# A change to a kernel

A Trainium2 kernel in raw Bass. Each change is traced through the code before it is run; then its result is given, and at the end why.

## The reference

~~~python
import numpy as np
import jax
import jax.numpy as jnp
def _softmax(x, axis=-1):
    return jax.nn.softmax(x, axis=axis)
def _gelu(x):
    return jax.nn.gelu(x, approximate=True)
def _silu(x):
    return jax.nn.silu(x)
def _sigmoid(x):
    return jax.nn.sigmoid(x)
def _layernorm(x, axis=-1, eps=1e-05):
    m = jnp.mean(x, axis=axis, keepdims=True)
    v = jnp.var(x, axis=axis, keepdims=True)
    return (x - m) / jnp.sqrt(v + eps)
def _scatter_add(tgt, idx, src, axis=0):
    return tgt.at[idx].add(src)
def _segment_sum(src, seg, n):
    return jax.ops.segment_sum(src, seg, n)
kernel_name = 'mk_adj_resnorm_d2_adj_r2_981c21'
def setup_inputs(seed: int=0):
    np.random.seed(seed)
    _w = jnp.asarray
    def _rec_inputs():
        import jax
        import jax.numpy as jnp
        _gk = jax.random.key(seed)
        x = -0.0002928 + 1 * jax.random.normal(jax.random.fold_in(_gk, 1), (4096, 256), jnp.float32)
        _a = jax.random.bernoulli(jax.random.fold_in(_gk, 2), 0.00195312, (4096, 4096))
        _a = jnp.logical_or(_a, jnp.eye(4096, dtype=bool))
        _af = _a.astype(jnp.float32)
        _af = _af * jax.random.uniform(jax.random.fold_in(_gk, 3), (4096, 4096), jnp.float32, 0.05, 1)
        adj = _af
        return (x, adj)
    x, adj = _rec_inputs()
    def _L0_gnn_setup():
        import jax, jax.numpy as jnp
        import numpy as np
        N_NODES = 4096
        DIM = 256
        key = jax.random.key(seed)
        k1, k2, k3, k4 = jax.random.split(key, 4)
        x = jax.random.normal(k1, (N_NODES, DIM), dtype=jnp.float32)
        adj = jax.random.uniform(k2, (N_NODES, N_NODES), dtype=jnp.float32)
        bound = 1.0 / np.sqrt(DIM)
        W = jax.random.uniform(k3, (DIM, DIM), minval=-bound, maxval=bound, dtype=jnp.float32)
        b = jax.random.uniform(k4, (DIM,), minval=-bound, maxval=bound, dtype=jnp.float32)
        return {'x': x, 'adj': adj, 'W': W, 'b': b}
    _L0_gnn_all = _L0_gnn_setup()
    _L0_gnn_in = {k: v for k, v in _L0_gnn_all.items() if k in ('W', 'b')}
    del _L0_gnn_all
    def _L1_gnn_setup():
        import jax, jax.numpy as jnp
        import numpy as np
        N = 4096
        D = 256
        key = jax.random.key(seed)
        ks = jax.random.split(key, 6)
        s = 1.0 / np.sqrt(D)
        return {'x': jax.random.normal(ks[0], (N, D), jnp.float32), 'spatial_encoding': jax.random.normal(ks[1], (N, N), jnp.float32), 'edge_encoding': jax.random.normal(ks[2], (N, N), jnp.float32), 'Wq': jax.random.normal(ks[3], (D, D), jnp.float32) * s, 'bq': jnp.zeros((D,), jnp.float32), 'Wk': jax.random.normal(ks[4], (D, D), jnp.float32) * s, 'bk': jnp.zeros((D,), jnp.float32), 'Wv': jax.random.normal(ks[5], (D, D), jnp.float32) * s, 'bv': jnp.zeros((D,), jnp.float32)}
    _L1_gnn_all = _L1_gnn_setup()
    _L1_gnn_in = {k: v for k, v in _L1_gnn_all.items() if k in ('Wq', 'bq', 'Wk', 'bk', 'Wv', 'bv')}
    del _L1_gnn_all
    return {'x': x, 'adj': adj, 'L0_gnn_W': _L0_gnn_in['W'], 'L0_gnn_b': _L0_gnn_in['b'], 'L1_gnn_Wq': _L1_gnn_in['Wq'], 'L1_gnn_bq': _L1_gnn_in['bq'], 'L1_gnn_Wk': _L1_gnn_in['Wk'], 'L1_gnn_bk': _L1_gnn_in['bk'], 'L1_gnn_Wv': _L1_gnn_in['Wv'], 'L1_gnn_bv': _L1_gnn_in['bv']}
def reference(x, adj, L0_gnn_W, L0_gnn_b, L1_gnn_Wq, L1_gnn_bq, L1_gnn_Wk, L1_gnn_bk, L1_gnn_Wv, L1_gnn_bv):
    import jax
    import jax.numpy as jnp
    def _L0_gnn_ref(x, adj, W, b):
        import jax, jax.numpy as jnp
        import numpy as np
        N_NODES = 4096
        DIM = 256
        agg = jnp.matmul(adj, x)
        out = jnp.matmul(agg, W.T) + b
        return jax.nn.relu(out)
    def _L1_gnn_ref(x, spatial_encoding, edge_encoding, Wq, bq, Wk, bk, Wv, bv):
        import jax, jax.numpy as jnp
        import numpy as np
        N = 4096
        D = 256
        q = x @ Wq.T + bq
        k = x @ Wk.T + bk
        v = x @ Wv.T + bv
        scale = 1.0 / jnp.sqrt(jnp.asarray(q.shape[-1], q.dtype))
        a = q @ k.T * scale + spatial_encoding + edge_encoding
        attn = jax.nn.softmax(a, axis=-1)
        return attn @ v
    x = _layernorm(x + _L0_gnn_ref(x, adj, L0_gnn_W, L0_gnn_b), axis=-1)
    x = _layernorm(x + _L1_gnn_ref(x, adj, adj, L1_gnn_Wq, L1_gnn_bq, L1_gnn_Wk, L1_gnn_bk, L1_gnn_Wv, L1_gnn_bv), axis=-1)
    return x
_drawn_inputs = setup_inputs
def setup_inputs(seed=0):
    import zlib
    import numpy as np
    out = dict(_drawn_inputs(seed))
    spreads = {'L1_gnn_bq': (0.0, 0.8), 'L1_gnn_bk': (0.0, 0.8), 'L1_gnn_bv': (0.0, 0.1)}
    factors = {}
    for name, (base, spread) in spreads.items():
        noise = np.random.default_rng([zlib.crc32(name.encode()), seed]).standard_normal(out[name].shape)
        drawn = base * np.exp(spread * noise) if base else spread * noise
        out[name] = jnp.asarray(drawn.astype(out[name].dtype))
    for name, factor in factors.items():
        out[name] = (out[name] * factor).astype(out[name].dtype)
    return out
~~~

## The kernel

This version passes the check below. Parts that the changes do not touch are left out, as marked.

~~~python
import concourse.bass as bass
from concourse import mybir
from contextlib import ExitStack
N, D, P = 4096, 256, 128
TILES = N // P
HALVES = D // P
BANK = 512
GROUPS = N // BANK
GT = BANK // P
AC = 4
ACW = N // AC
JA = ACW // P
SC = 4
SCW = N // SC
HC = N // BANK
S = 32
QUADS = P // S
QW = N // QUADS
PC = 4
CT = TILES // PC
EPS = 1e-5
HI, LO = 0, 1
RSQRT_MAGIC = 0x5F3759DF
NEWTON_STEPS = 3
F32 = mybir.dt.float32
F32R = mybir.dt.float32r
I32 = mybir.dt.int32
ALU = mybir.AluOpType
ACT = mybir.ActivationFunctionType
AX_X = mybir.AxisListType.X
def two_layers(nc, xT, x, adjT, adj, w0T, wqT, wkT, wvT, b0, bq, bk, bv, eye, out):
    q_dram = nc.dram_tensor("q_scratch", (TILES, P, 2, HALVES, P), F32, kind="Internal").ap()
    x1_dram = nc.dram_tensor("x1_scratch", (TILES, P, D), F32, kind="Internal").ap()
    x1b_dram = nc.dram_tensor("x1_bv_scratch", (TILES, P, D), F32, kind="Internal").ap()
    base = (nc.sbuf_base + 63) // 64 * 64
    KB = 1024
    R_RHS, R_K, R_SPLIT, R_Q, R_WORK, R_SMALL = (base + k * KB for k in (0, 64, 128, 144, 148, 196))
    def at(name, shape, dt, offset):
        return nc.alloc_sbuf_tensor_at(name, shape, dt, offset=offset)
    rhs_split = at("rhs_split", [P, TILES, 2, D], F32R, R_RHS)
# ... lines 41 to 50 left out
    q_stage = at("q_stage", [P, 2, 2, HALVES, BANK], F32R, R_WORK + 8 * KB)
    w_split = at("w_split", [P, 3, 2, HALVES, D], F32R, R_WORK + 24 * KB)
    b0_all = at("b0_all", [P, D], F32, R_WORK + 36 * KB)
    bv_all = at("bv_all", [P, D], F32, R_WORK + 37 * KB)
    x1b = at("x1b", [P, 2, D], F32, R_WORK + 38 * KB)
    scores = at("scores", [P, N], F32, R_WORK)
    dealt = at("dealt", [P, QUADS, QW], F32, R_WORK + 16 * KB)
# ... lines 58 to 60 left out
    def little(name, shape, dt=F32):
        words = 1
        for n in shape[1:]:
            words *= n
        t = at(name, shape, dt, small[0])
        small[0] += (4 * words + 31) // 32 * 32
# ... lines 67 to 80 stand in the diff
    row_max = little("row_max", [P, 1])
    neg_max = little("neg_max", [P, 2, 1])
    row_sum_of = little("row_sum_of", [P, 2, SC])
    row_sum = little("row_sum", [P, 1])
    inv_sum = little("inv_sum", [P, 2, 1])
    with ExitStack() as ctx:
        def psum(name):
            return ctx.enter_context(nc.psum_tensor(name, [P, BANK], F32))
        def sem(name):
            return ctx.enter_context(nc.semaphore(name))
        s_pair = [ctx.enter_context(nc.psum_tensor(f"s_pair{i}", [P, 2, BANK], F32)) for i in range(2)]
        s_bank = [s_pair[i // 2][:, i % 2, :] for i in range(4)]
        t_bank = [psum(f"t_bank{i}") for i in range(2)]
        o_bank = [psum(f"o_bank{i}") for i in range(2)]
        w0_loaded = sem("w0_loaded")
        w_loaded = sem("w_loaded")
        const_loaded = sem("const_loaded")
# ... lines 98 to 110 left out
        a_ready = sem("a_ready")
        a_used = sem("a_used")
        agg_read = sem("agg_read")
# ... lines 114 to 120 stand in the diff
        g_loaded = [sem(f"g_loaded{i}") for i in range(2)]
        g_transposed = sem("g_transposed")
        g_hi = sem("g_hi")
# ... lines 124 to 129 stand in the diff
        q_loaded = [sem(f"q_loaded{i}") for i in range(2)]
        adj_loaded = [sem(f"adj_loaded{i}") for i in range(2)]
        p_dealt = [sem(f"p_dealt{i}") for i in range(QUADS)]
# ... lines 133 to 137 left out
        p_ready = sem("p_ready")
        pT_raw = sem("pT_raw")
        pT_hi = sem("pT_hi")
        pT_ready = sem("pT_ready")
        pv_done = sem("pv_done")
        sum_found = sem("sum_found")
# ... lines 144 to 150 stand in the diff
        ln_eps = sem("ln_eps")
# ... lines 152 to 157 stand in the diff
            engine.sem_inc(held[name], 1)
        block = ctx.enter_context(nc.Block())
        def by_quadrant(bank):
            return bank.rearrange("p (a n) -> p a n", a=QUADS)
        def k_nodes(i, slot, part, half):
            return (k_split[:, part, half, :].rearrange("p (a n) -> p a n", a=QUADS)
                    [:, :, bass.ds((2 * i + slot) * P, P)])
        @block.sync
        def _(sp):
            sp.dma_start(w_raw[:, 0], w0T).then_inc(w0_loaded, 16)
            def load_x0(i, slot, again):
                if again:
                    sp.wait_ge(x0_split, 2 * i + slot - 1)
                sp.dma_start(x0_raw[:, slot], xT[2 * i + slot]).then_inc(x0_loaded[slot], 16)
            load_x0(0, 0, False)
            load_x0(0, 1, False)
            for n, w in enumerate((wqT, wkT, wvT)):
                sp.dma_start(w_raw[:, n + 1], w).then_inc(w_loaded, 16)
            sp.dma_start(b0_all[:, :], b0.partition_broadcast(P)).then_inc(const_loaded, 16)
            sp.dma_start(bv_all[:, :], bv.partition_broadcast(P)).then_inc(const_loaded, 16)
            sp.dma_start(bq_raw[:, :], bq).then_inc(const_loaded, 16)
            sp.dma_start(bk_col[:, :], bk).then_inc(const_loaded, 16)
            sp.dma_start(ident[:, :], eye).then_inc(const_loaded, 16)
            for c in range(AC):
                sp.dma_start(a_raw[:, c], adjT[0][:, c]).then_inc(a_loaded[c], 16)
            for slot in range(2):
                sp.dma_start(resid[:, slot], x[slot]).then_inc(x_loaded[slot], 16)
            with sp.Fori(1, GROUPS // 2) as i:
                for slot in range(2):
                    load_x0(i, slot, True)
            def load_a(t):
                for c in range(AC):
                    sp.wait_ge(a_ready, AC * (t - 1) + c + 1)
                    sp.dma_start(a_raw[:, c], adjT[t][:, c]).then_inc(a_loaded[c], 16)
            load_a(1)
            with sp.Fori(1, TILES // 2) as i:
                for slot in range(2):
                    load_a(2 * i + slot)
                    sp.wait_ge(x_added, 2 * i + slot - 1)
                    sp.dma_start(resid[:, slot], x[2 * i + slot]).then_inc(x_loaded[slot], 16)
            sp.wait_ge(a_ready, AC * TILES)
            def load_group(i, slot, again):
                g = 2 * i + slot
                if again:
                    sp.wait_ge(g_transposed, HALVES * (g - 1))
                for s in range(2):
                    sp.wait_ge(x1_stored[s], 16 * GT // 2 * (g + 1))
# ... lines 205 to 211 left out
            def load_adj(t, c):
                sp.dma_start(adj_ring[:, c % 2], adj[t][:, bass.ds(c * SCW, SCW)]).then_inc(adj_loaded[c % 2], 16)
            load_adj(0, 0)
            load_adj(0, 1)
            for slot in range(2):
                sp.wait_ge(q_stored[slot], 16 * GT)
            for slot in range(2):
                sp.dma_start(q_tile[:, slot].bitcast(F32), q_dram[slot]).then_inc(q_loaded[slot], 16)
            sp.wait_ge(x_added, TILES)
            for slot in range(2):
                sp.wait_ge(x1b_stored[slot], 16 * TILES // 2)
            for slot in range(2):
                sp.dma_start(resid[:, slot], x1b_dram[slot]).then_inc(x1b_loaded[slot], 16)
                sp.wait_ge(q_stored[slot], 16 * GT * GROUPS // 2)
            def feed(i, slot, before, last):
                t = 2 * i + slot
                for c in (2, 3):
                    sp.wait_ge(s_ready, SC * t + c - 1)
                    load_adj(t, c)
                if not last:
                    if before >= 1:
                        sp.wait_ge(s_product, SC * t)
                        sp.dma_start(q_tile[:, 1 - slot].bitcast(F32), q_dram[t + 1]
                                     ).then_inc(q_loaded[1 - slot], 16)
                    for c in (0, 1):
                        sp.wait_ge(s_ready, SC * t + c + 3)
                        load_adj(t + 1, c)
                if before >= 2:
                    sp.wait_ge(o_read, t - 1)
                    sp.dma_start(resid[:, slot], x1b_dram[t]).then_inc(x1b_loaded[slot], 16)
                for a in range(QUADS):
# ... lines 243 to 251 stand in the diff
                feed(i, 0, 2, False)
                feed(i, 1, 2, False)
# ... lines 254 to 256 left out
        def _(pe):
# ... lines 258 to 285 left out
            def aggregate(t, slot, again):
                if again:
                    pe.wait_ge(agg_read, t - 1)
                for c in range(AC):
                    pe.wait_ge(a_ready, AC * t + c + 1)
                    for j in range(JA):
# ... lines 292 to 295 left out
                        done = pe.matmul(o_bank[slot][:, D:2 * D], a_split[:, slot, c, LO, cols],
                                         rhs_split[:, jt, HI, :], start=False, stop=(jt == TILES - 1))
                    done.then_inc(a_used, 1)
            aggregate(0, 0, False)
            aggregate(1, 1, False)
            with pe.Fori(1, TILES // 2) as i:
                aggregate(2 * i, 0, True)
                aggregate(2 * i + 1, 1, True)
            result_bank = s_bank + [o[:, :] for o in o_bank]
            pe.wait_ge(const_loaded, 80)
            pe.wait_ge(w_ready, 3)
            def transpose_group(i, slot, again):
                g = 2 * i + slot
                pe.wait_ge(g_loaded[slot], 16 * (i + 1))
                for h in range(HALVES):
                    if again:
                        pe.wait_ge(g_split, HALVES * (g - 1) + h + 1)
                    for k in range(GT):
# ... lines 314 to 316 left out
            def project_columns(i, slot, which, again):
                g = 2 * i + slot
                for half in range(HALVES):
                    r = 2 * which + half
                    if again:
                        pe.wait_ge(qkv_ready, 6 * (g - 1) + r + 1)
# ... lines 323 to 332 left out
            def project_v(i, slot, again):
                g = 2 * i + slot
                for pair in range(2):
                    r = 4 + pair
                    if again:
                        pe.wait_ge(qkv_ready, 6 * (g - 1) + r + 1)
                    elif pair == 0:
                        pe.wait_ge(agg_read, TILES)
                    project_rows(result_bank[r], slot, pair,
                                 lambda part, h: w_split[:, 2, part, h, :]).then_inc(qkv_product, 1)
            def qkv_group(i, slot, again, last):
                g = 2 * i + slot
                pe.wait_ge(g_split, HALVES * (g + 1))
# ... lines 346 to 358 left out
            def score(i, slot, again):
                t = 2 * i + slot
                pe.wait_ge(q_loaded[slot], 16 * (i + 1))
                for c in range(SC):
                    if again or c >= 2:
                        pe.wait_ge(s_ready, SC * t + c - 1)
                    for b in range(2):
                        cols = slice((2 * c + b) * BANK, (2 * c + b + 1) * BANK)
                        for h in range(HALVES):
                            done = three_passes(s_bank[2 * (c % 2) + b],
                                                lambda part: q_tile[:, slot, part, h, :],
                                                lambda part: k_split[:, part, h, cols],
                                                h == 0, h == HALVES - 1)
                    done.then_inc(s_product, 1)
            def attend(t, slot, again):
                if again:
                    pe.wait_ge(o_read, t - 1)
                for c in range(HC):
                    pe.wait_ge(pT_ready, HC * t + c + 1)
                    for k in range(GT):
                        jt = c * GT + k
                        pe.matmul(o_bank[slot][:, :], pT_split[:, c % 4, HI, k, :], rhs_split[:, jt, :, :],
                                  start=(jt == 0), stop=False)
                        done = pe.matmul(o_bank[slot][:, D:2 * D], pT_split[:, c % 4, LO, k, :],
                                         rhs_split[:, jt, HI, :], start=False, stop=(jt == TILES - 1))
                    done.then_inc(pv_done, 1)
            pe.wait_ge(qkv_ready, 6 * (GROUPS - 1) + 4)
            score(0, 0, False)
            score(0, 1, True)
            pe.wait_ge(qkv_ready, 6 * GROUPS)
            attend(0, 0, False)
            score(1, 0, True)
            attend(1, 1, False)
            with pe.Fori(1, TILES // 2 - 1) as i:
                score(i, 1, True)
                attend(2 * i, 0, True)
                score(i + 1, 0, True)
                attend(2 * i + 1, 1, True)
            score(TILES // 2 - 1, 1, True)
            attend(TILES - 2, 0, True)
            attend(TILES - 1, 1, True)
        @block.scalar
        def _(act):
            act.wait_ge(w0_loaded, 16)
            act.activation(w0_split[:, HI], w_raw[:, 0], ACT.Copy).then_inc(w0_hi, 1)
            def y_group(i, slot, again):
# ... lines 405 to 408 left out
                act.activation(xT_split[:, slot, HI], x0_raw[:, slot], ACT.Copy).then_inc(x0_hi, 1)
            def y_rows(i, slot):
                for pair in range(2):
                    act.wait_ge(y_product, 2 * (2 * i + slot) + pair + 1)
                    act.activation(rhs_split[:, bass.ds(GT * (2 * i + slot) + 2 * pair, 2), HI, :],
                                   s_bank[2 * slot + pair].rearrange("p (k d) -> p k d", k=2),
                                   ACT.Copy).then_inc(y_hi, 1)
# ... lines 416 to 424 left out
            def a_tile(i, slot, again):
                t = 2 * i + slot
                for c in range(AC):
# ... lines 428 to 430 left out
                    act.activation(a_split[:, slot, c, HI], a_raw[:, c], ACT.Copy).then_inc(a_hi, 1)
# ... lines 432 to 434 left out
            for n in range(3):
                act.activation(w_split[:, n, HI], w_raw[:, n + 1], ACT.Copy).then_inc(w_hi, 1)
# ... lines 437 to 439 left out
            result_bank = s_bank + [o[:, :] for o in o_bank]
            def group_hi(i, slot, again):
                g = 2 * i + slot
                for h in range(HALVES):
                    act.wait_ge(g_transposed, HALVES * g + h + 1)
                    if again:
                        act.wait_ge(qkv_product, 6 * (g - 1))
                    act.activation(xT_split[:, slot, HI, h], t_bank[h][:, :], ACT.Copy).then_inc(g_hi, 1)
            def result_hi(i, slot, r, again):
                g = 2 * i + slot
                act.wait_ge(qkv_product, 6 * g + r + 1)
# ... lines 451 to 458 stand in the diff
                else:
                    act.activation(rhs_split[:, bass.ds(GT * g + 2 * (r - 4), 2), HI, :],
                                   result_bank[r].rearrange("p (k d) -> p k d", k=2),
                                   ACT.Copy).then_inc(qkv_hi, 1)
# ... lines 463 to 477 left out
            def exp(t, slot, c):
# ... lines 479 to 481 left out
                act.activation(s, s, ACT.Exp, bias=neg_max[:, slot, :], scale=2.0,
                               accum_out=row_sum_of[:, slot, c:c + 1]).then_inc(p_ready, 1)
            def pT_hi_part(t, c, again):
                act.wait_ge(pT_raw, PC * t + c // 2 + 1)
                if again or c >= 4:
                    act.wait_ge(pv_done, HC * t + c - 3)
                act.activation(pT_split[:, c % 4, HI], pT[:, c // 2 % 2, c % 2 * GT:(c % 2 + 1) * GT],
                               ACT.Copy).then_inc(pT_hi, 1)
            def step(t, slot, before, last):
                for c in range(4):
                    pT_hi_part(t, c, before >= 1)
                for c in range(SC):
                    if not last:
                        exp(t + 1, 1 - slot, c)
                    pT_hi_part(t, 4 + c, True)
# ... lines 497 to 499 left out
            step(1, 1, 1, False)
            with act.Fori(1, TILES // 2 - 1) as i:
                step(2 * i, 0, 2, False)
                step(2 * i + 1, 1, 2, False)
            step(TILES - 2, 0, 2, False)
# ... lines 505 to 533 stand in the diff
            lo_part(w0_split[:, LO], w_raw[:, 0], w0_split[:, HI]).then_inc(w0_ready, 1)
            def y_group(i, slot):
                dve.wait_ge(x0_hi, 2 * i + slot + 1)
                lo_part(xT_split[:, slot, LO], x0_raw[:, slot], xT_split[:, slot, HI]).then_inc(x0_split, 1)
            def y_rows(i, slot):
                for pair in range(2):
                    dve.wait_ge(y_hi, 2 * (2 * i + slot) + pair + 1)
                    rows = bass.ds(GT * (2 * i + slot) + 2 * pair, 2)
                    lo_part(rhs_split[:, rows, LO, :],
                            s_bank[2 * slot + pair].rearrange("p (k d) -> p k d", k=2),
                            rhs_split[:, rows, HI, :]).then_inc(y_ready, 1)
            y_group(0, 0)
            y_group(0, 1)
            with dve.Fori(1, GROUPS // 2) as i:
                y_rows(i - 1, 0)
                y_group(i, 0)
                y_rows(i - 1, 1)
                y_group(i, 1)
            y_rows(GROUPS // 2 - 1, 0)
            y_rows(GROUPS // 2 - 1, 1)
            scale = 0.5 * D ** -0.5
            dve.wait_ge(const_loaded, 80)
            dve.tensor_scalar(bq_col[:, :], bq_raw[:, :], scale, None, ALU.mult)
            dve.tensor_scalar(w_raw[:, 1], w_raw[:, 1], scale, None, ALU.mult).then_inc(wq_scaled, 1)
            def a_tile(t, slot):
                for c in range(AC):
                    dve.wait_ge(a_hi, AC * t + c + 1)
# ... lines 561 to 581 stand in the diff
                dve.wait_ge(w_hi, n + 1)
                lo_part(w_split[:, n, LO], w_raw[:, n + 1], w_split[:, n, HI]).then_inc(w_ready, 1)
# ... lines 584 to 593 left out
            result_bank = s_bank + [o[:, :] for o in o_bank]
            def group_lo(i, slot):
                g = 2 * i + slot
                for h in range(HALVES):
                    dve.wait_ge(g_hi, HALVES * g + h + 1)
                    lo_part(xT_split[:, slot, LO, h], t_bank[h][:, :], xT_split[:, slot, HI, h]).then_inc(g_split, 1)
# ... lines 600 to 611 stand in the diff
                    lo_part(rhs_split[:, rows, LO, :], result_bank[r].rearrange("p (k d) -> p k d", k=2),
                            rhs_split[:, rows, HI, :]).then_inc(qkv_ready, 1)
# ... lines 614 to 626 left out
            qkv_group(GROUPS // 2 - 1, 1, True)
            def add_adj(i, slot, c, again):
# ... lines 629 to 635 stand in the diff
                                         in1=adj_ring[:, c % 2, :],
                                         scale=1.0, scalar=-3.0e38, op0=ALU.add, op1=ALU.max,
                                         accum_out=row_max_of[:, c:c + 1]).then_inc(s_ready, 1)
            def whole_max(t, slot):
                dve.wait_ge(s_ready, SC * (t + 1))
                dve.tensor_reduce(row_max[:, :], row_max_of[:, :], AX_X, ALU.max).then_inc(max_found, 1)
                dve.wait_ge(max_found, t + 1)
                dve.tensor_scalar(neg_max[:, slot, :], row_max[:, :], -2.0, None, ALU.mult).then_inc(max_ready, 1)
            def transpose_p(t, c, again):
                if again or c >= 2:
# ... lines 646 to 652 stand in the diff
            def pT_lo(t, c):
                dve.wait_ge(pT_hi, HC * t + c + 1)
                lo_part(pT_split[:, c % 4, LO], pT[:, c // 2 % 2, c % 2 * GT:(c % 2 + 1) * GT],
                        pT_split[:, c % 4, HI]).then_inc(pT_ready, 1)
            def invert_sum(t, slot):
# ... lines 658 to 680 stand in the diff
                for c in range(PC):
                    transpose_p(t, c, before >= 1)
                    if c < 2:
                        pT_lo(t, 2 * c)
                        pT_lo(t, 2 * c + 1)
                    if c == 2:
                        invert_sum(t, slot)
                    if not last:
# ... lines 689 to 707 stand in the diff
                add_adj(0, 0, c, False)
# ... lines 709 to 731 stand in the diff
                pool.dma_start(x1b_dram[t], x1b[:, slot, :]).then_inc(x1b_stored[slot], 16)
            keep_x1(0, 0, False)
            keep_x1(0, 1, False)
            with pool.Fori(1, TILES // 2) as i:
                keep_x1(i, 0, True)
                keep_x1(i, 1, True)
            with pool.Fori(0, GROUPS // 2) as i:
                for slot in range(2):
                    g = 2 * i + slot
                    hold(pool, "gpsimd", qkv_ready, 6 * g + HALVES)
                    for k in range(GT):
# ... lines 743 to 753 stand in the diff
    import numpy as np
    import concourse.bacc as bacc
    from concourse.bass_utils import run_bass_kernel_spmd
# ... lines 757 to 762 stand in the diff
        return np.ascontiguousarray(np.asarray(w).T.reshape(HALVES, P, D).transpose(1, 0, 2))
    def column(b):
        return np.ascontiguousarray(np.asarray(b).reshape(HALVES, P).T)
    arrays = {
        "xT": np.ascontiguousarray(x.reshape(GROUPS, BANK, HALVES, P).transpose(0, 3, 2, 1)),
# ... lines 768 to 774 stand in the diff
        "wvT": features_first(L1_gnn_Wv),
        "b0": np.ascontiguousarray(L0_gnn_b),
        "bq": column(L1_gnn_bq),
        "bk": column(L1_gnn_bk),
        "bv": np.ascontiguousarray(L1_gnn_bv),
        "eye": np.eye(P, dtype=np.float32),
    }
    nc = bacc.Bacc("TRN2", target_bir_lowering=False, num_devices=1)
    args = [nc.dram_tensor(f"in_{name}", a.shape, mybir.dt.from_np(a.dtype), kind="ExternalInput").ap()
            for name, a in arrays.items()]
    out = nc.dram_tensor("out", (TILES, P, D), F32, kind="ExternalOutput").ap()
    two_layers(nc, *args, out)
    r = run_bass_kernel_spmd(nc, [{f"in_{name}": a for name, a in arrays.items()}], core_ids=[0])
    return np.ascontiguousarray(r.results[0]["out"].reshape(TILES, QUADS, S, D).transpose(1, 0, 2, 3)).reshape(N, D)
~~~

## The check

Each version is built for the chip and then run in the instruction-level simulator with its race detector on. The run must end, and the outputs must be finite and agree with the reference within bounds. A version can fail by a data race, a semaphore race, a deadlock, NaN or inf, wrong values, a read of memory that it has not written, or a refusal by the build. The simulator fills memory that was never written with NaN and refuses most reads of bytes that still belong to an earlier tile.

## Change 1, to the kernel above

~~~diff
--- before.py
+++ after.py
@@ -67,14 +67,17 @@
         return t
     ident = little("ident", [P, P])
     resid = little("resid", [P, 2, D])
-    acc = little("acc", [P, D])
+    acc = little("acc", [P, 2, D])
+    q_raw = little("q_raw", [P, HALVES, BANK])
     normed = little("normed", [P, 2, D])
     bq_raw = little("bq_raw", [P, HALVES])
     bq_col = little("bq_col", [P, HALVES])
     bk_col = little("bk_col", [P, HALVES])
     stats = little("stats", [P, 6])
-    mean_var = little("mean_var", [P, 2])
-    var_eps = little("var_eps", [P, 1])
+    mean_var = little("mean_var", [P, 2, 2])
+    var_eps = little("var_eps", [P, 2, 1])
+    half_bits = little("half_bits", [P, 1])
+    guess = little("guess", [P, 2, 1])
     newton_a = little("newton_a", [P, 1])
     rstd = little("rstd", [P, 1])
     row_max_of = little("row_max_of", [P, SC])
@@ -114,7 +117,6 @@
         agg_biased = sem("agg_biased")
         x_loaded = [sem(f"x_loaded{i}") for i in range(2)]
         x_added = sem("x_added")
-        x1_ready = sem("x1_ready")
         x1b_ready = sem("x1b_ready")
         x1_stored = [sem(f"x1_stored{i}") for i in range(2)]
         x1b_stored = [sem(f"x1b_stored{i}") for i in range(2)]
@@ -124,6 +126,7 @@
         g_split = sem("g_split")
         g_used = sem("g_used")
         qkv_product = sem("qkv_product")
+        q_biased = sem("q_biased")
         qkv_hi = sem("qkv_hi")
         qkv_ready = sem("qkv_ready")
         q_stored = [sem(f"q_stored{i}") for i in range(2)]
@@ -144,7 +147,6 @@
         sum_inverted = sem("sum_inverted")
         o_half = sem("o_half")
         o_read = sem("o_read")
-        out_ready = sem("out_ready")
         out_stored = [sem(f"out_stored{i}") for i in range(2)]
         ln_stats = sem("ln_stats")
         ln_mean = sem("ln_mean")
@@ -152,6 +154,7 @@
         ln_shifted = sem("ln_shifted")
         ln_seed = sem("ln_seed")
         ln_newton = sem("ln_newton")
+        ln_done = sem("ln_done")
         held = {name: sem(f"held_{name}") for name in ("vector", "gpsimd")}
         def hold(engine, name, semaphore, value):
             engine.wait_ge(semaphore, value)
@@ -243,9 +246,7 @@
                     if a == 0 and before >= 1:
                         sp.wait_ge(pT_raw, PC * t)
                     sp.wait_ge(p_ready, SC * t + a + 1)
-                    for q in range(QUADS):
-                        sp.dma_start(dealt[a * S:(a + 1) * S, q, :],
-                                     scores[q * S:(q + 1) * S, a * QW:(a + 1) * QW]).then_inc(p_dealt[a], 16)
+                    sp.dma_start(dealt[a * S:(a + 1) * S], scores[:, a * QW:(a + 1) * QW]).then_inc(p_dealt[a], 16)
             feed(0, 0, 0, False)
             feed(0, 1, 1, False)
             with sp.Fori(1, TILES // 2 - 1) as i:
@@ -451,8 +452,11 @@
                 if r < 2:
                     if again:
                         act.wait_ge(q_stored[slot], 16 * GT * i)
-                    act.activation(q_stage[:, slot, HI, r], result_bank[r], ACT.Identity,
-                                   bias=bq_col[:, r:r + 1]).then_inc(qkv_hi, 1)
+                    act.activation(q_raw[:, r, :].rearrange("p (w i s) -> p w s i", w=GT, s=QUADS),
+                                   result_bank[r].rearrange("p (w s i) -> p w s i", w=GT, s=QUADS),
+                                   ACT.Identity, bias=bq_col[:, r:r + 1]).then_inc(q_biased, 1)
+                    act.wait_ge(q_biased, HALVES * g + r + 1)
+                    act.activation(q_stage[:, slot, HI, r], q_raw[:, r, :], ACT.Copy).then_inc(qkv_hi, 1)
                 elif r < 4:
                     act.activation(k_nodes(i, slot, HI, r - 2), by_quadrant(result_bank[r]), ACT.Identity,
                                    bias=bk_col[:, r - 2:r - 1]).then_inc(qkv_hi, 1)
@@ -505,29 +509,20 @@
             step(TILES - 1, 1, 2, True)
         @block.vector
         def _(dve):
-            def layer_norm(n, write):
-                dve.bn_stats(stats[:, :], acc[:, :]).then_inc(ln_stats, 1)
+            def norm_stats(n, slot, again):
+                dve.bn_stats(stats[:, :], acc[:, slot, :]).then_inc(ln_stats, 1)
+                if again:
+                    dve.wait_ge(ln_done, n - 1)
                 hold(dve, "vector", ln_stats, n + 1)
-                dve.bn_aggr(mean_var[:, :], stats[:, :]).then_inc(ln_mean, 1)
+                dve.bn_aggr(mean_var[:, slot, :], stats[:, :]).then_inc(ln_mean, 1)
                 dve.wait_ge(ln_mean, n + 1)
-                dve.tensor_scalar(var_eps[:, :], mean_var[:, 1:2], EPS, None, ALU.add).then_inc(ln_eps, 1)
+                dve.tensor_scalar(var_eps[:, slot, :], mean_var[:, slot, 1:2], EPS, None, ALU.add).then_inc(ln_eps, 1)
                 dve.wait_ge(ln_eps, n + 1)
-                dve.tensor_scalar(newton_a[:, :].bitcast(I32), var_eps[:, :].bitcast(I32), 1, None,
+                dve.tensor_scalar(half_bits[:, :].bitcast(I32), var_eps[:, slot, :].bitcast(I32), 1, None,
                                   ALU.logical_shift_right).then_inc(ln_shifted, 1)
                 dve.wait_ge(ln_shifted, n + 1)
-                dve.tensor_scalar(rstd[:, :].bitcast(I32), newton_a[:, :].bitcast(I32), -1.0,
+                dve.tensor_scalar(guess[:, slot, :].bitcast(I32), half_bits[:, :].bitcast(I32), -1.0,
                                   float(RSQRT_MAGIC), ALU.mult, ALU.add).then_inc(ln_seed, 1)
-                dve.wait_ge(ln_seed, n + 1)
-                for k in range(NEWTON_STEPS):
-                    before = 3 * NEWTON_STEPS * n + 3 * k
-                    dve.scalar_tensor_tensor(out=newton_a[:, :], in0=rstd[:, :], scalar=rstd[:, :],
-                                             in1=var_eps[:, :], op0=ALU.mult, op1=ALU.mult).then_inc(ln_newton, 1)
-                    dve.wait_ge(ln_newton, before + 1)
-                    dve.tensor_scalar(newton_a[:, :], newton_a[:, :], -0.5, 1.5, ALU.mult, ALU.add).then_inc(ln_newton, 1)
-                    dve.wait_ge(ln_newton, before + 2)
-                    dve.tensor_tensor(rstd[:, :], rstd[:, :], newton_a[:, :], ALU.mult).then_inc(ln_newton, 1)
-                    dve.wait_ge(ln_newton, before + 3)
-                return dve.tensor_scalar(write, acc[:, :], mean_var[:, 0:1], rstd[:, :], ALU.subtract, ALU.mult)
             def lo_part(out, whole, hi):
                 return dve.tensor_tensor(out, whole, hi.bitcast(F32), ALU.subtract)
             dve.wait_ge(w0_hi, 1)
@@ -561,21 +556,20 @@
                     lo_part(a_split[:, slot, c, LO], a_raw[:, c], a_split[:, slot, c, HI]).then_inc(a_ready, 1)
             def first_layer(i, slot, again):
                 t = 2 * i + slot
-                if again or slot == 1:
-                    dve.wait_ge(x1_ready, t)
+                if again:
+                    dve.wait_ge(ln_done, t - 1)
                 dve.wait_ge(a_used, AC * (t + 1))
-                dve.tensor_tensor(acc[:, :], o_bank[slot][:, D:2 * D], b0_all[:, :], ALU.add).then_inc(agg_biased, 1)
+                dve.tensor_tensor(acc[:, slot, :], o_bank[slot][:, D:2 * D], b0_all[:, :], ALU.add
+                                  ).then_inc(agg_biased, 1)
                 dve.wait_ge(agg_biased, t + 1)
-                dve.tensor_tensor(acc[:, :], o_bank[slot][:, 0:D], acc[:, :], ALU.add).then_inc(agg_read, 1)
+                dve.tensor_tensor(acc[:, slot, :], o_bank[slot][:, 0:D], acc[:, slot, :], ALU.add
+                                  ).then_inc(agg_read, 1)
                 dve.wait_ge(agg_read, t + 1)
                 dve.wait_ge(x_loaded[slot], 16 * (i + 1))
-                dve.scalar_tensor_tensor(out=acc[:, :], in0=acc[:, :], scalar=0.0, in1=resid[:, slot, :],
-                                         op0=ALU.max, op1=ALU.add).then_inc(x_added, 1)
+                dve.scalar_tensor_tensor(out=acc[:, slot, :], in0=acc[:, slot, :], scalar=0.0,
+                                         in1=resid[:, slot, :], op0=ALU.max, op1=ALU.add).then_inc(x_added, 1)
                 dve.wait_ge(x_added, t + 1)
-                if again:
-                    dve.wait_ge(x1_stored[slot], 16 * i)
-                    dve.wait_ge(x1b_ready, t - 1)
-                layer_norm(t, normed[:, slot, :]).then_inc(x1_ready, 1)
+                norm_stats(t, slot, again)
             a_tile(0, 0)
             a_tile(1, 1)
             for n in range(3):
@@ -600,12 +594,12 @@
             def result_lo(i, slot, r):
                 g = 2 * i + slot
                 dve.wait_ge(qkv_hi, 6 * g + r + 1)
-                if r < 4:
-                    hi, lo, bias = (
-                        (q_stage[:, slot, HI, r], q_stage[:, slot, LO, r], bq_col[:, r:r + 1]) if r < 2 else
-                        (k_nodes(i, slot, HI, r - 2), k_nodes(i, slot, LO, r - 2), bk_col[:, r - 2:r - 1]))
-                    whole = result_bank[r] if r < 2 else by_quadrant(result_bank[r])
-                    dve.scalar_tensor_tensor(out=lo, in0=whole, scalar=bias, in1=hi.bitcast(F32),
+                if r < 2:
+                    lo_part(q_stage[:, slot, LO, r], q_raw[:, r, :], q_stage[:, slot, HI, r]).then_inc(qkv_ready, 1)
+                elif r < 4:
+                    dve.scalar_tensor_tensor(out=k_nodes(i, slot, LO, r - 2), in0=by_quadrant(result_bank[r]),
+                                             scalar=bk_col[:, r - 2:r - 1],
+                                             in1=k_nodes(i, slot, HI, r - 2).bitcast(F32),
                                              op0=ALU.add, op1=ALU.subtract).then_inc(qkv_ready, 1)
                 else:
                     rows = bass.ds(GT * g + 2 * (r - 4), 2)
@@ -629,7 +623,7 @@
                 t = 2 * i + slot
                 dve.wait_ge(adj_loaded[c % 2], 32 * t + 16 * (c // 2 + 1))
                 if again:
-                    dve.wait_ge(p_dealt[c], 16 * QUADS * t)
+                    dve.wait_ge(p_dealt[c], 16 * t)
                 hold(dve, "vector", s_product, SC * t + c + 1)
                 dve.tensor_tensor_reduce(out=scores[:, c * SCW:(c + 1) * SCW],
                                          in0=s_pair[c % 2].rearrange("p b n -> p (b n)"),
@@ -646,7 +640,7 @@
                     dve.wait_ge(pT_ready, HC * t + 2 * c - 2)
                 if c == 0:
                     for a in range(QUADS):
-                        dve.wait_ge(p_dealt[a], 16 * QUADS * (t + 1))
+                        dve.wait_ge(p_dealt[a], 16 * (t + 1))
                 dve.transpose(pT[:, c % 2].rearrange("p w (q i) -> p q w i", q=QUADS),
                               dealt[:, :, c * CT * S:(c + 1) * CT * S].rearrange("p q (w i) -> p q w i", i=S)
                               ).then_inc(pT_raw, 1)
@@ -658,23 +652,21 @@
                 dve.tensor_reduce(row_sum[:, :], row_sum_of[:, slot, :], AX_X, ALU.add).then_inc(sum_found, 1)
                 dve.wait_ge(sum_found, t + 1)
                 dve.reciprocal(inv_sum[:, slot, :], row_sum[:, :]).then_inc(sum_inverted, 1)
-            def residual(i, slot, again):
+            def residual(i, slot):
                 t = 2 * i + slot
-                if again:
-                    dve.wait_ge(out_ready, t)
                 dve.wait_ge(sum_inverted, t + 1)
+                dve.wait_ge(ln_done, TILES + t - 1)
                 dve.wait_ge(pv_done, HC * (t + 1))
                 dve.wait_ge(x1b_loaded[slot], 16 * (i + 1))
-                dve.scalar_tensor_tensor(out=acc[:, :], in0=o_bank[slot][:, D:2 * D], scalar=inv_sum[:, slot, :],
-                                         in1=resid[:, slot, :], op0=ALU.mult, op1=ALU.add).then_inc(o_half, 1)
+                dve.scalar_tensor_tensor(out=acc[:, slot, :], in0=o_bank[slot][:, D:2 * D],
+                                         scalar=inv_sum[:, slot, :], in1=resid[:, slot, :],
+                                         op0=ALU.mult, op1=ALU.add).then_inc(o_half, 1)
                 dve.wait_ge(o_half, t + 1)
-                dve.scalar_tensor_tensor(out=acc[:, :], in0=o_bank[slot][:, 0:D], scalar=inv_sum[:, slot, :],
-                                         in1=acc[:, :], op0=ALU.mult, op1=ALU.add).then_inc(o_read, 1)
+                dve.scalar_tensor_tensor(out=acc[:, slot, :], in0=o_bank[slot][:, 0:D],
+                                         scalar=inv_sum[:, slot, :], in1=acc[:, slot, :],
+                                         op0=ALU.mult, op1=ALU.add).then_inc(o_read, 1)
                 dve.wait_ge(o_read, t + 1)
-            def second_norm(i, slot, again):
-                if again:
-                    dve.wait_ge(out_stored[slot], 16 * i)
-                layer_norm(TILES + 2 * i + slot, normed[:, slot, :]).then_inc(out_ready, 1)
+                norm_stats(TILES + t, slot, True)
             def step(i, slot, before, last):
                 t = 2 * i + slot
                 behind, ahead = (i - 1 + slot, 1 - slot), (i + slot, 1 - slot)
@@ -689,19 +681,13 @@
                         add_adj(*ahead, c, True)
                 if not last:
                     whole_max(t + 1, 1 - slot)
+                pT_lo(t, 4)
                 if before >= 1:
-                    residual(*behind, before >= 2)
-                pT_lo(t, 4)
-                pT_lo(t, 5)
-                if before >= 1:
-                    second_norm(*behind, before >= 3)
-                pT_lo(t, 6)
-                pT_lo(t, 7)
+                    residual(*behind)
+                for c in range(5, HC):
+                    pT_lo(t, c)
             for slot in range(2):
                 dve.wait_ge(q_stored[slot], 16 * GT * GROUPS // 2)
-                dve.wait_ge(x1_stored[slot], 16 * TILES // 2)
-            dve.wait_ge(x1b_ready, TILES)
-            dve.wait_ge(x1_ready, TILES)
             for slot in range(2):
                 dve.wait_ge(x1b_stored[slot], 16 * TILES // 2)
             for c in range(SC):
@@ -709,23 +695,42 @@
             whole_max(0, 0)
             step(0, 0, 0, False)
             step(0, 1, 1, False)
-            step(1, 0, 2, False)
-            step(1, 1, 3, False)
-            with dve.Fori(2, TILES // 2 - 1) as i:
-                step(i, 0, 3, False)
-                step(i, 1, 3, False)
-            step(TILES // 2 - 1, 0, 3, False)
-            step(TILES // 2 - 1, 1, 3, True)
-            residual(TILES // 2 - 1, 1, True)
-            second_norm(TILES // 2 - 1, 1, True)
+            with dve.Fori(1, TILES // 2 - 1) as i:
+                step(i, 0, 2, False)
+                step(i, 1, 2, False)
+            step(TILES // 2 - 1, 0, 2, False)
+            step(TILES // 2 - 1, 1, 2, True)
+            residual(TILES // 2 - 1, 1)
         @block.gpsimd
         def _(pool):
             pool.wait_ge(const_loaded, 80)
+            def normalise(n, slot):
+                hold(pool, "gpsimd", ln_seed, n + 1)
+                r = guess[:, slot, :]
+                for k in range(NEWTON_STEPS):
+                    before = 4 * NEWTON_STEPS * n + 4 * k
+                    pool.tensor_tensor(newton_a[:, :], r, r, ALU.mult).then_inc(ln_newton, 1)
+                    pool.wait_ge(ln_newton, before + 1)
+                    pool.tensor_tensor(newton_a[:, :], newton_a[:, :], var_eps[:, slot, :], ALU.mult
+                                       ).then_inc(ln_newton, 1)
+                    hold(pool, "gpsimd", ln_newton, before + 2)
+                    pool.tensor_scalar(newton_a[:, :], newton_a[:, :], -0.5, 1.5, ALU.mult, ALU.add
+                                       ).then_inc(ln_newton, 1)
+                    pool.wait_ge(ln_newton, before + 3)
+                    pool.tensor_tensor(rstd[:, :], r, newton_a[:, :], ALU.mult).then_inc(ln_newton, 1)
+                    r = rstd[:, :]
+                    if k < NEWTON_STEPS - 1:
+                        pool.wait_ge(ln_newton, before + 4)
+                hold(pool, "gpsimd", ln_newton, 4 * NEWTON_STEPS * (n + 1))
+                pool.tensor_scalar(normed[:, slot, :], acc[:, slot, :], mean_var[:, slot, 0:1], rstd[:, :],
+                                   ALU.subtract, ALU.mult).then_inc(ln_done, 1)
             def keep_x1(i, slot, again):
                 t = 2 * i + slot
-                pool.wait_ge(x1_ready, t + 1)
-                if again:
+                if again:
+                    pool.wait_ge(x1_stored[slot], 16 * i)
                     pool.wait_ge(x1b_stored[slot], 16 * i)
+                normalise(t, slot)
+                pool.wait_ge(ln_done, t + 1)
                 pool.tensor_tensor(x1b[:, slot, :], normed[:, slot, :], bv_all[:, :], ALU.add).then_inc(x1b_ready, 1)
                 pool.dma_start(x1_dram[t], normed[:, slot, :]).then_inc(x1_stored[slot], 16)
                 hold(pool, "gpsimd", x1b_ready, t + 1)
@@ -743,11 +748,20 @@
                         pool.dma_start(q_dram[GT * g + k].rearrange("p s h n -> p (s h) n"),
                                        q_stage[:, slot].bitcast(F32).rearrange("p s h n -> p (s h) n")[:, :, k * P:(k + 1) * P]
                                        ).then_inc(q_stored[slot], 16)
-            with pool.Fori(0, TILES // 2) as i:
-                for slot in range(2):
-                    t = 2 * i + slot
-                    hold(pool, "gpsimd", out_ready, t + 1)
-                    pool.dma_start(out[t], normed[:, slot, :]).then_inc(out_stored[slot], 16)
+            for slot in range(2):
+                pool.wait_ge(x1_stored[slot], 16 * TILES // 2)
+            def finish(i, slot, again):
+                t = 2 * i + slot
+                if again:
+                    pool.wait_ge(out_stored[slot], 16 * i)
+                normalise(TILES + t, slot)
+                hold(pool, "gpsimd", ln_done, TILES + t + 1)
+                pool.dma_start(out[t], normed[:, slot, :]).then_inc(out_stored[slot], 16)
+            finish(0, 0, False)
+            finish(0, 1, False)
+            with pool.Fori(1, TILES // 2) as i:
+                finish(i, 0, True)
+                finish(i, 1, True)
             for slot in range(2):
                 pool.wait_ge(out_stored[slot], 16 * TILES // 2)
 def kernel(x, adj, L0_gnn_W, L0_gnn_b, L1_gnn_Wq, L1_gnn_bq, L1_gnn_Wk, L1_gnn_bk, L1_gnn_Wv, L1_gnn_bv):
@@ -757,6 +771,8 @@
     def tile_order(a):
         a = np.asarray(a)
         return a.reshape(QUADS, TILES, S, -1).transpose(1, 0, 2, 3).reshape(a.shape)
+    def score_order(a):
+        return a.reshape(TILES, QUADS, S, -1).transpose(0, 2, 1, 3).reshape(a.shape)
     x, adj = tile_order(x), tile_order(adj)
     adj_tiled = tile_order(adj.T).T
     def features_first(w):
@@ -768,7 +784,7 @@
         "x": np.ascontiguousarray(x.reshape(TILES, P, D)),
         "adjT": np.ascontiguousarray(
             adj_tiled.reshape(TILES, P, AC, JA, P).transpose(0, 4, 2, 3, 1)).reshape(TILES, P, AC, ACW),
-        "adj": np.ascontiguousarray(adj.reshape(TILES, P, N)),
+        "adj": np.ascontiguousarray(score_order(adj)).reshape(TILES, P, N),
         "w0T": features_first(L0_gnn_W),
         "wqT": features_first(L1_gnn_Wq),
         "wkT": features_first(L1_gnn_Wk),
~~~

### Trace

1. Hunks in order.
- Little tensors: `acc` becomes [P,2,D]; `q_raw` [P,2,512]; `mean_var`, `var_eps` two slots; `half_bits`, `guess` new.
- Semaphores: `x1_ready`, `out_ready` removed; `q_biased`, `ln_done` added.
- SP `feed`: four deal DMAs become one, `p_dealt[a]` +16 instead of +64.
- ACT `result_hi`, r<2: biased permuted copy to `q_raw`, then HI rounding.
- DVE `norm_stats` stops at `guess`; `first_layer`, `residual` use `acc[:, slot]` and `ln_done`; `second_norm` is gone.
- DVE `result_lo` r<2 reads `q_raw`; `p_dealt` thresholds drop to 16t and 16(t+1).
- DVE `step` order and loops; Pool `normalise`, `keep_x1`, `finish`.
- Host: `adj` passes through `score_order`.

2. Space. Growth per partition: acc +1024 B, q_raw 2·512·4 = 4096 B, small tensors each padded to 32 B (half_bits 32, guess 32, others about 0). Growth is about 5184 B. R_SMALL starts at base + 196 KiB; usable is about 208 KiB, leaving about 12 KiB. Printed tenants: ident 512, resid 2048, acc 2048, q_raw 4096, normed 2048 = 10752 B. Then bq_raw, bq_col, bk_col, stats, mean_var, var_eps, half_bits, guess, newton_a, rstd, row_max_of, row_max, neg_max, row_sum_of, row_sum, inv_sum: 16 × 32 = 512. Total 11264 B = 11 KiB. That is 196 + 11 = 207 KiB above base; about 208 KiB is the usable figure of the Trainium skill's SBUF page, so at most about 1 KiB remains. The value of base and lines 58 to 60 are not printed; the printed part fits.

3. The deal. Destination `dealt[a*32:(a+1)*32]` is [32, 4, 1024]; source `scores[:, a*1024:(a+1)*1024]` is [128,1024]. Shapes differ, element counts match: 131072 each. In flat order source row p = 4·r + q goes to partition 32a+r, block q. So row p of a score tile lands at (r = p//4, q = p%4). Formerly row q·32+r landed there. Is the row order changed to suit? `score_order` reshapes (TILES, QUADS, S) to (TILES, S, QUADS): new row s·4+q is old row q·32+s. That matches. Does the build accept unequal shapes? The printed code shows DMA shape matching elsewhere only: `rearrange("p s h n -> p (s h) n")` on both `x1`-like sides. The q-store there has q_dram [P,(s h)=4,P] against [P,4,128], equal. Here 3-D against 2-D; a DMA works on element streams, and the partition side takes dim 0 from each operand: [32 rows][4][1024] and [128 rows][1024], both legal in the partition rule of the Trainium skill's DMA page. Whether the builder compares shapes is not shown.

4. Q rows. `q_raw` write: input columns "(w s i)" with w=4, s=4, so i=32: permuted view "p w s i". Output "p (w i s) -> p w s i" with w=4, s=4. So output column w·128 + i·4 + s takes input w·128 + s·32 + i. Query row order inside each 128-tile becomes i·4+s, agreeing with `score_order`. K stays in its column order, unaffected. Score column order of adj is untouched by a row permutation: `reshape(TILES, QUADS, S, -1)` on rows only.

5. After transposition: `dealt` partition 32a+r, [q, n]; `transpose` on 32x32 blocks gives pT partition 32a+n', columns (w, q, i) with i = r. So pT columns are q·32+r, the original tile order; `o_bank` rows are then in old order. But row_sum and max belong to score order: `row_sum_of[:, slot]` partition p = 4r+q, whereas `o_bank` row is q·32+r. `residual` multiplies `o_bank[slot]` row m by `inv_sum[:, slot]` row m. Is it a mismatch? Row m=1 of o_bank is (q=0, r=1), whose score row is 4; `inv_sum` row 1 is score row 1, i.e. (q=1, r=0), old row 32. `neg_max` is consistent with the exponent rows, but the reciprocal belongs to another query.

6. Does something reorder row sums? `invert_sum` prints `dve.tensor_reduce(row_sum[:, :], row_sum_of[:, slot, :], ...)` then `reciprocal(inv_sum[:, slot, :], row_sum[:, :])`, with no permutation, and its unprinted line precedes the reduce and is unchanged by the diff. In the pT view "p w (q i) -> p q w i", the column is q·32+i, and `attend` uses `pT_split[:, c%4, HI, k, :]` as stationary, so output row = pT column = q·32+i. 7. Corrected rows for small cases: o_bank row 0 takes inv_sum row 0 (score row 0, right); o_bank row 1 needs score row 4, gets 1; o_bank row 32 needs score row 1, gets 32; row 127 needs score row 4·31+3 = 127, right. In a middle row, 64 = (q=2, r=0) needs score row 2. Most rows of every tile are normalised with another query's sum. The sums are of 4096 exponentials relative to each row's own maximum, so they differ from row to row; `row_max_of` subtraction makes the sums depend on each row's peak.

8. Could the residual compensate? `resid` holds `x1b_dram[t]`, in tile order, and `out` is untiled by `reshape(TILES, QUADS, S, D)`, still tile order. Only the reciprocals are misplaced; the layer norm that follows cannot cancel this, because x1 is added unscaled.

9. Remaining: `q_raw` is one buffer for both slots. Group g writes row r after `qkv_product` 6g+r+1, and the PE makes it only after `pe.wait_ge(qkv_ready, 6 * (g - 1) + r + 1)`, which follows the old `lo_part` read. ACT's own read-back is covered by `act.wait_ge(q_biased, HALVES * g + r + 1)`.

10. `guess`, `var_eps`, `mean_var` slot reuse: at n=2 the aggregate waits `ln_done` 1, so tile 0 is normalised; `half_bits` is written and read on DVE behind `ln_shifted`. `acc` at t=2 waits `ln_done` 1; `residual` at t=0 waits 31, met by 32 first-layer normalisations.

11. Pool counts: Newton adds 4·3 = 12 per n and final hold is 12(n+1); for n=0, k=2, `before`=8 and the last wait is 12. Are Pool operands in SBUF? `acc`, `guess`, `normed` all are, so no PSUM access. `newton_a` and `rstd` reuse across tiles sits behind the `ln_done` waits in `keep_x1` and `finish`.

12. Deadlock: DVE `residual(t)` needs `ln_done` 32+t-1, made by `finish(t-2)`; `finish` needs only `ln_seed` and its own stores, and Pool reaches it after q and x1 stores, which no second-phase DVE work feeds. For t=31 the wait is 62, met by `finish` of t=29. Score reuse: `p_dealt[c]` 16t is met by exactly t one-DMA deals.

13. Weighing: ordering and counts close in the printed lines, and space fits narrowly. What remains is certain on every schedule: row sums stay in score order (4r+q) while `o_bank` rows return to tile order (32q+r), and `inv_sum` is applied by partition. Finite wrong outputs are forecast; the doubt is how far the bounds tolerate mixed reciprocals, and the builder's view of the unequal DMA shapes.

Verdict before the run: it gives wrong values (chance of passing: 12 in 100).

### Result

The version gave wrong values.

~~~text
output 0 (4096, 256): relative error 6.741e-02 (under 2e-2 is asked for); farthest at (2293, 154): 1.4188488721847534 for -0.1522843986749649
~~~

## Trying a fix

Step 5 found it: `inv_sum` in row order 4r+q meets `o_bank` in row order 32q+r. Relative error 6.741e-02 (2e-2 allowed), with 1.4188 for -0.1523 at (2293, 154), fits. One row order is needed; `transpose` supplies it on writing `pT`, without moving sums between partitions.

~~~diff
--- before.py
+++ after.py
@@ -453,6 +453,5 @@
                     if again:
                         act.wait_ge(q_stored[slot], 16 * GT * i)
-                    act.activation(q_raw[:, r, :].rearrange("p (w i s) -> p w s i", w=GT, s=QUADS),
-                                   result_bank[r].rearrange("p (w s i) -> p w s i", w=GT, s=QUADS),
+                    act.activation(q_raw[:, r, :], result_bank[r],
                                    ACT.Identity, bias=bq_col[:, r:r + 1]).then_inc(q_biased, 1)
                     act.wait_ge(q_biased, HALVES * g + r + 1)
@@ -642,5 +641,5 @@
                     for a in range(QUADS):
                         dve.wait_ge(p_dealt[a], 16 * (t + 1))
-                dve.transpose(pT[:, c % 2].rearrange("p w (q i) -> p q w i", q=QUADS),
+                dve.transpose(pT[:, c % 2].rearrange("p w (i q) -> p q w i", q=QUADS),
                               dealt[:, :, c * CT * S:(c + 1) * CT * S].rearrange("p q (w i) -> p q w i", i=S)
                               ).then_inc(pT_raw, 1)
@@ -772,6 +771,4 @@
         a = np.asarray(a)
         return a.reshape(QUADS, TILES, S, -1).transpose(1, 0, 2, 3).reshape(a.shape)
-    def score_order(a):
-        return a.reshape(TILES, QUADS, S, -1).transpose(0, 2, 1, 3).reshape(a.shape)
     x, adj = tile_order(x), tile_order(adj)
     adj_tiled = tile_order(adj.T).T
@@ -785,5 +782,5 @@
         "adjT": np.ascontiguousarray(
             adj_tiled.reshape(TILES, P, AC, JA, P).transpose(0, 4, 2, 3, 1)).reshape(TILES, P, AC, ACW),
-        "adj": np.ascontiguousarray(score_order(adj)).reshape(TILES, P, N),
+        "adj": np.ascontiguousarray(adj.reshape(TILES, P, N)),
         "w0T": features_first(L0_gnn_W),
         "wqT": features_first(L1_gnn_Wq),
~~~

The single deal still puts score row 4r+q at partition 32a+r, block q. The new view writes it to `pT` column 4r+q, so `o_bank`, `inv_sum`, `resid` and `out` all use tile order once Q and `adj` stay unpermuted. Counts and space are unchanged. The new risk is the step of 4 in the output of `transpose`, if the build demands a contiguous innermost run; it keeps three free dimensions, so passing is likely. Chance of passing: 88 in 100.

The patched version passed the check.

The pass confirms that one row order cures the fault, and that the build accepts an output step of 4; the patched version was not run on a chip. The single deal and the split normalisation stay, while the query and `adj` permutations are given up. The pass through `q_raw` is left without a purpose: `result_hi` could round from the bank again, as before the change. No hunk was tested alone.

## Why change 1 failed

The deciding rule, that a [P, 1] scalar is read per partition, is the Trainium skill's (VectorE page). In the original kernel the four DMAs of a quadrant dealt score row 32q+r to partition 32a+r, block q, so sums and outputs shared tile order. After the change 4r+q = 32q+r holds only for rows 0 and 127. A chip would compute the same wrong values (not run).

The trace in hindsight. Steps 5 and 7 decided it, comparing the row order of `o_bank` with that of `inv_sum`. Two false statements: 3 calls the two sides of the `rearrange` store `x1`-like, though they are `q_dram` and `q_stage` (nothing rests on it), and 6 says of `invert_sum` "its unprinted line precedes the reduce"; the hunk headed -658 begins with the reduce, directly under the `def`, so no such line exists. The conclusion of 6, no permutation, stands.

Step 7's "Most rows" recounts to 126 of 128. Step 9 leans on the `again` arguments of the left-out `qkv_group` calls. Step 2 left base unsettled and step 3 left the unequal DMA shapes open; the first result settles both, since the version was built and ran to a value comparison, and the patched version keeps the same deal and passes.

To carry over. When a change permutes the rows of a tile and a later step undoes the permutation for the data, check that every per-row statistic taken in between, here the softmax sums, is in the same row order as the data before it is applied by partition.
